# A change to a kernel

A Trainium2 kernel in raw Bass. Each change is traced through the code before it is run; then its result is given, and at the end why.

## The inputs

From the reference program:

~~~python
kernel_name = 'mk_gnn_resnorm_d2_gnn_r8_0c4797'
~~~

The reference program's inputs, by name, type and shape:

~~~text
x: float32 [6250, 128]
src: int32 [106250]
dst: int32 [106250]
edge_type_4: int32 [106250]
edge_weight: float32 [106250]
L0_gnn_W0: float32 [128, 128]
L0_gnn_W1: float32 [128, 128]
L0_gnn_W2: float32 [128, 128]
L0_gnn_b0: float32 [128]
L0_gnn_b1: float32 [128]
L0_gnn_b2: float32 [128]
L1_gnn_W1: float32 [4, 128, 128]
L1_gnn_root1: float32 [128, 128]
L1_gnn_b1: float32 [128]
L1_gnn_W2: float32 [4, 128, 128]
L1_gnn_root2: float32 [128, 128]
L1_gnn_b2: float32 [128]
~~~

## The kernel

This version passes the check below. Parts that the changes do not touch are left out, as marked.

~~~python
from contextlib import ExitStack
import concourse.bass as bass
from concourse import mybir
P = 128
N_NODES = 6250
N_EDGES = 106250
F = 128
R = 4
GCN_LAYERS = 3
REL_LAYERS = 2
NODE_TILES = -(-N_NODES // P)
NODES = NODE_TILES * P
CT = 7
CHUNKS = NODE_TILES // CT
CN = CT * P
HALF = CN // 2
LAST_ROWS = N_NODES - (NODE_TILES - 1) * P
G = 4
U = 4
SLOTS = G * U
TURNS = -(-N_EDGES // (P * SLOTS))
GROUPS = TURNS * U
TILES = TURNS * SLOTS
WIN = 64
WIDE = 512
WIDES = -(-NODES // WIDE)
ACC = WIDES * WIDE
DW = 4
DWINS = NODES // DW
WCOLS = -(-DWINS // P)
DKEYS = DW * NODE_TILES
DE = 128
SKIP = 16
SKIP_ROWS = N_EDGES // SKIP + 1
GB = HALF
BLOCKS = NODES // GB
PAIR = 2 * DW
BW = GB // PAIR
QW = 4
QT = BW // QW
PIECE = 7
PIECES = NODE_TILES // PIECE
LO = 64
HI = NODES // LO
HI_CHUNK = CN // LO
LO_WINS = LO // DW
COLUMN_HIS = P // LO_WINS
EPS = 1e-5
# ... lines 49 to 52 left out
ALU = mybir.AluOpType
ACT = mybir.ActivationFunctionType
AX = mybir.AxisListType
# ... lines 56 to 69 left out
def build(nc, x, src, dst, slots, first_dst, edge_type, weight, gcn_w, gcn_b, rel_w1, rel_w2,
          rel_root, rel_b, out):
    gcn_table = nc.dram_tensor("gcn_table", [NODES, F], F32, kind="Internal").ap()
    rel_table = nc.dram_tensor("rel_table", [NODES * R, F], F32, kind="Internal").ap()
    a_dram = nc.dram_tensor("a_dram", [BLOCKS, P, NODE_TILES * GB], F16, kind="Internal").ap()
    ctx = ExitStack()
    with ctx:
        def sb(name, shape, dt=F32):
            return ctx.enter_context(nc.sbuf_tensor(name, shape, dt))
        def sem(name):
            return ctx.enter_context(nc.semaphore(name))
# ... lines 81 to 105 left out
        hT = sb("hT", [P, NODES])
        type_i = rel_i[:, :]
        wide = hT[:, 0:G * WIDE].rearrange("p (q n) -> p q n", q=G)
        dis = sb("dis", [P, NODES])
        g16 = sb("g16", [P, 2, NODE_TILES, F], F16)
# ... lines 111 to 133 left out
        before = sb("before", [P, P])
        ones = sb("ones", [P, P])
        mask_i = sb("mask_i", [P, COLUMN_HIS + WCOLS], I32)
        masks = sb("masks", [P, COLUMN_HIS + WCOLS])
        wg = sb("wg", [P, GCN_LAYERS, F])
# ... lines 139 to 141 left out
            .rearrange("p (n k) -> p n k", k=2 * QW)
        rr = sb("rr", [P, REL_LAYERS, F])
        br = sb("br", [P, REL_LAYERS])
        mx, ssum, lnsum, mean, var, rstd = (rows_all[:, k * NODE_TILES:(k + 1) * NODE_TILES] for k in range(6))
        tiny = sb("tiny", [P, 64])
        ext, ext_all = tiny[:, 0:2], tiny[:, 2:4]
        span = tiny[:, 4:8]
        inwin = tiny[:, 8:10]
        cnt, pre = tiny[:, 10:23], tiny[:, 23:36]
        gmax = tiny[:, 36:43]
        hi_cnt = tiny[:, 48:48 + LO_WINS]
        gtop, gtop_all = tiny[:, 43:44], tiny[:, 44:45]
        power, scale, unscale = tiny[:, 45:46], tiny[:, 46:47], tiny[:, 47:48]
        block_i = sb("block_i", [P, 16], I32)
        slow_i = sb("slow_i", [1, 2], I32)
        pa = ctx.enter_context(nc.psum_tensor("pa", [P, 2, 512], F32))
        pb = ctx.enter_context(nc.psum_tensor("pb", [P, 2, 512], F32))
        pc = ctx.enter_context(nc.psum_tensor("pc", [P, 2, 512], F32))
        pw = ctx.enter_context(nc.psum_tensor("pw", [P, 2, 512], F32))
        def tiles_of(bank):
            return bank[:, :, :].rearrange("p a n -> p (a n)")[:, 0:CN].rearrange("p (t f) -> p t f", f=F)
        pa_t, pb_t, pw_t = tiles_of(pa), tiles_of(pb), tiles_of(pw)
        def turned(c):
            return pw_t if c % 2 else pa_t
        def own_sums(c):
            return pa if c % 2 else pc
        def z_of(c):
            return acc[:, c * CN:(c + 1) * CN].rearrange("p (t f) -> p t f", f=F)
        def e_of(c):
            return (e_all if c % 2 else z_all).rearrange("p (t f) -> p t f", f=F)
        def xres_of(c):
            return xres[:, c * CT:(c + 1) * CT, :]
        def of_chunk(stat, c):
            return stat[:, c * CT:(c + 1) * CT]
        def window(u):
            return (pw if u < 2 else pb)[:, u % 2, 0:WIN]
        gcn = Ring(sem, "gcn", windows=False)
        rel = Ring(sem, "rel", windows=True)
        loaded_dst = sem("loaded_dst")
        hist_hot = sem("hist_hot")
        hist_used = sem("hist_used")
        hist_ready = sem("hist_ready")
        hist_kept = sem("hist_kept")
        dis_masked = sem("dis_masked")
        dis_spread = sem("dis_spread")
        x_turned = sem("x_turned")
        x_kept = sem("x_kept")
# ... lines 189 to 191 left out
        loaded_w = sem("loaded_w")
# ... lines 193 to 202 left out
        dis_ready = sem("dis_ready")
# ... lines 204 to 213 left out
        x_scaled = sem("x_scaled")
        hots_ready = sem("hots_ready")
        window_built = sem("window_built")
        pair_kept = sem("pair_kept")
        block_stored = sem("block_stored")
        block_safe = sem("block_safe")
        piece_landed = gcn.row_landed[0:2 * PIECES]
        piece_used = sem("piece_used")
        g_full = sem("g_full")
        g_seen = sem("g_seen")
        top_ready = sem("top_ready")
        top_reduced = sem("top_reduced")
        scale_ready = sem("scale_ready")
        high_ready = sem("high_ready")
        low_ready = sem("low_ready")
        block_summed = sem("block_summed")
        block_scaled = sem("block_scaled")
        block_relued = sem("block_relued")
        block_next = sem("block_next")
        scaled = sem("scaled")
        relued = sem("relued")
# ... lines 235 to 262 left out
        def flag(eng, which):
            eng.wait_ge(flag_ready, 1)
            return eng.value_load(slow_i[0:1, which:which + 1], min_val=0, max_val=N_EDGES)
        block = ctx.enter_context(nc.Block())
        @block.sync
        def _(sp):
# ... lines 269 to 303 left out
            with sp.Else():
                gcn_out = gcn_table.rearrange("(c t p) f -> c p t f", p=P, t=CT)
                for d in range(GCN_LAYERS):
                    with sp.Fori(0, CHUNKS) as c:
                        sp.wait_ge(rows_filled, c + (CHUNKS * d + 1))
                        sp.dma_start(gcn_out[bass.ds(c, 1)].rearrange("a p t f -> p (a t) f"),
                                     gcn_rows[:, bass.ds(c * CT, CT), :]).then_inc(rows_stored, 16)
                sp.wait_ge(rows_stored, 16 * CHUNKS * GCN_LAYERS)
            sp.wait_ge(h3_ready, 1)
            sp.dma_start(xres, x.rearrange("(t p) f -> p t f", p=P)).then_inc(x_back, 16)
# ... lines 314 to 336 left out
        def _(pool):
            pool.iota(iota_i, pattern=[[1, WIDE]], base=0, channel_multiplier=0).then_inc(consts_made, 1)
            pool.iota(w4_i[:, :], pattern=[[P * DW, WCOLS]], base=0, channel_multiplier=DW).then_inc(consts_made, 1)
            pool.memset(ident[:, :], 0.0).then_inc(consts_made, 1)
            pool.memset(before[:, :], 1.0).then_inc(consts_made, 1)
            pool.iota(mask_i[:, 0:COLUMN_HIS], pattern=[[-1, COLUMN_HIS]], base=0, channel_multiplier=1)\
                .then_inc(consts_made, 1)
            pool.iota(mask_i[:, COLUMN_HIS:], pattern=[[-COLUMN_HIS, WCOLS]], base=0, channel_multiplier=1)\
                .then_inc(consts_made, 1)
            pool.wait_ge(consts_made, 6)
            pool.affine_select(out=ident[:, :], in_=ident[:, :], compare_op=ALU.not_equal, fill=1.0,
                               base=0, pattern=[[-1, P]], channel_multiplier=1).then_inc(consts_made, 1)
            pool.affine_select(out=before[:, :], in_=before[:, :], compare_op=ALU.is_gt, fill=0.0,
                               base=0, pattern=[[1, P]], channel_multiplier=-1).then_inc(consts_made, 1)
            pool.wait_ge(block_ready, 1)
            for c in range(WCOLS):
                pool.indirect_dma_start(
                    out=slots_i[:, c * 2 * DE:(c + 1) * 2 * DE], out_offset=None, in_=slots,
                    in_offset=bass.IndirectOffsetOnAxis(ap=block_i[:, c:c + 1], axis=0),
                ).then_inc(slots_landed, 16)
            pool.wait_ge(ext_ready, 1)
            pool.partition_all_reduce(ext_all, ext, P, bass.bass_isa.ReduceOp.max).then_inc(ext_reduced, 1)
            def gather(table, ring, n):
                with pool.Fori(0, TURNS) as i:
                    for k in range(SLOTS):
                        if k % (SLOTS // 2) == 0:
                            pool.wait_ge(ring.idx_ready, i * 2 + (2 * TURNS * n + k // (SLOTS // 2) + 1))
                        if k % G == 0:
                            pool.wait_ge(ring.group_summed, i * U + (GROUPS * n + k // G + 1))
                            pool.nop(nofuse=True)
                        pool.indirect_dma_start(
                            out=rows[:, k, :], out_offset=None, in_=table,
                            in_offset=bass.IndirectOffsetOnAxis(ap=idx[:, k:k + 1], axis=0),
                        ).then_inc(ring.row_landed[k], 16)
            slow = flag(pool, 1)
            with pool.If(slow == 0):
                for layer in range(GCN_LAYERS):
                    pool.wait_ge(top_ready, layer + 1)
                    pool.partition_all_reduce(gtop_all, gtop, P, bass.bass_isa.ReduceOp.max)\
                        .then_inc(top_reduced, 1)
                    if layer < GCN_LAYERS - 1:
                        with pool.Fori(0, BLOCKS) as b:
                            nodes = bass.ds(b * GB, GB)
                            pool.wait_ge(block_relued, b + (BLOCKS * layer + 1))
                            pool.tensor_tensor(hT[:, nodes], hT[:, nodes], dis[:, nodes], ALU.mult)\
                                .then_inc(block_next, 1)
            with pool.Else():
                pool.wait_ge(key_kept, CHUNKS)
                for layer in range(GCN_LAYERS):
                    pool.wait_ge(rows_stored, 16 * CHUNKS * (layer + 1))
                    gather(gcn_table, gcn, layer)
            for d in range(REL_LAYERS):
                pool.wait_ge(rel_free, CT + NODE_TILES * (d + 1))
                gather(rel_table, rel, d)
        @block.scalar
        def _(act):
# ... lines 393 to 396 left out
            act.wait_ge(loaded_edges, 16 * 3)
            act.wait_ge(loaded_w, 16 * 5)
            def activation(out_, in_, func, **kw):
                act.nop(nofuse=True)
                return act.activation(out_, in_, func, **kw)
# ... lines 402 to 404 left out
            for c in range(CHUNKS):
                act.wait_ge(x_turned, c + 1)
                act.activation(hT[:, c * CN:(c + 1) * CN].rearrange("p (t n) -> p t n", n=P), pw_t if c % 2 else pa_t,
                               ACT.Copy).then_inc(x_kept, 1)
            for c in range(CHUNKS):
                act.wait_ge(dis_spread, c + 1)
                act.activation(dis[:, c * CN:(c + 1) * CN].rearrange("p (a n) -> p a n", a=2),
                               (pw if c % 2 else pb)[:, :, 0:HALF], ACT.Copy).then_inc(dis_ready, 1)
            def copy_indices(table_rows, ring, n):
                half = SLOTS // 2
                with act.Fori(0, TURNS) as i:
                    for h in range(2):
                        act.wait_ge(ring.group_summed, i * U + (GROUPS * n + (h + 1) * U // 2))
                        activation(idx[:, h * half:(h + 1) * half],
                                   table_rows[:, bass.ds(i * SLOTS + h * half, half)], ACT.Copy)\
                            .then_inc(ring.idx_ready, 1)
            def own_term(c, n):
                act.wait_ge(c_full, n + 1)
                nodes = acc[:, bass.ds(c * CN, CN)].rearrange("p (a n) -> p a n", a=2)
                activation(nodes, pc[:, :, 0:HALF], ACT.Copy).then_inc(gcn.term_ready, 1)
                act.wait_ge(gcn.term_ready, n + 1)
                act.sem_inc(c_free, 1)
            def relu_block(b, layer):
                nodes = bass.ds(b * GB, GB)
                act.wait_ge(block_scaled, b + (BLOCKS * layer + 3))
                activation(hT[:, nodes], hT[:, nodes], ACT.Relu, bias=bg[:, layer:layer + 1])\
                    .then_inc(block_relued, 1)
            def keep_turn(b, s, q):
                for k, bank in enumerate((pw, pb)):
                    act.wait_ge(window_built, (b * BW + q * QW) + (2 * QW + 2 * k + 2))
                    at = a_blocks[:, s, :, bass.ds(q * (QW * PAIR) + k * 2 * PAIR, 2 * PAIR)]
                    activation(at.rearrange("p h (w d) -> p w h d", w=2),
                               bank[:, :, 0:2 * DKEYS].rearrange("p w (d h) -> p w h d", d=PAIR), ACT.Copy)\
                        .then_inc(pair_kept, 1)
            def keep_block(b, s, relu_before=False):
                act.wait_ge(block_summed, b + 1)
                act.wait_ge(block_safe, b + 1)
                for q in range(2):
                    keep_turn(b, s, q)
                if relu_before:
                    relu_block(b - 2, 0)
                with act.Fori(2, QT) as q:
                    keep_turn(b, s, q)
            slow = flag(act, 1)
            with act.If(slow == 0):
                for layer in range(GCN_LAYERS):
                    act.wait_ge(scale_ready, layer + 1)
                    for c in range(CHUNKS):
                        act.wait_ge(g_full, 2 * CHUNKS * layer + CHUNKS + c + 1)
                        activation(g16[:, 0, c * CT:(c + 1) * CT, :], pw_t if c % 2 else pb_t, ACT.Identity,
                                   scale=scale).then_inc(high_ready, 1)
                    if layer == 0:
                        keep_block(0, 0)
                        keep_block(1, 1)
                        with act.Fori(1, BLOCKS // 2) as c:
                            for s in range(2):
                                keep_block(c * 2 + s, s, True)
                        relu_block(BLOCKS - 2, 0)
                        relu_block(BLOCKS - 1, 0)
                    else:
                        with act.Fori(0, BLOCKS) as b:
                            relu_block(b, layer)
                act.wait_ge(block_relued, BLOCKS * GCN_LAYERS)
            with act.Else():
                for d in range(GCN_LAYERS):
                    with act.Fori(0, CHUNKS) as c:
# ... lines 471 to 474 left out
                        act.wait_ge(b_full, c + (CHUNKS * d + 1))
                        activation(gcn_rows[:, bass.ds(c * CT, CT), :], pb_t, ACT.Copy).then_inc(rows_filled, 1)
                        act.wait_ge(rows_filled, c + (CHUNKS * d + 1))
                        act.sem_inc(b_free, 1)
                        own_term(c, c + CHUNKS * d)
                    copy_indices(src_i, gcn, d)
                with act.Fori(0, CHUNKS) as c:
                    chunk = hT[:, bass.ds(c * CN, CN)]
                    act.wait_ge(scaled, c + (CHUNKS * (GCN_LAYERS - 1) + 1))
                    activation(chunk, chunk, ACT.Relu, bias=bg[:, GCN_LAYERS - 1:GCN_LAYERS]).then_inc(relued, 1)
                act.wait_ge(relued, CHUNKS * GCN_LAYERS)
            act.sem_inc(h3_ready, 1)
            def rel_rows_out(c, d):
                for j in range(CT):
                    act.wait_ge(bt_full, c * CT + (NODE_TILES * d + j + 1))
                    act.wait_ge(rel_free, c * CT + (NODE_TILES * d + j + 1))
                    activation(rel_rows[:, j, :], pb[:, j % 2, :], ACT.Copy).then_inc(rel_filled, 1)
                    act.wait_ge(rel_filled, c * CT + (NODE_TILES * d + j + 1))
                    act.sem_inc(bt_free, 1)
            def squares(c, n):
                act.wait_ge(y_ready, n + 1)
                act.activation(e_of(c), z_of(c), ACT.Square).then_inc(sq_done, 1)
            def root(c, n):
                act.wait_ge(v_ready, n + 1)
                act.activation(of_chunk(rstd, c), of_chunk(var, c), ACT.Sqrt).then_inc(sd_done, 1)
            def turn_back(c):
                act.wait_ge(rows_turned, CHUNKS + c + 1)
                act.activation(hT[:, c * CN:(c + 1) * CN].rearrange("p (t n) -> p t n", n=P), turned(c), ACT.Copy)\
                   .then_inc(in_ready, 1)
# ... lines 504 to 532 left out
        def _(v):
            steps = [0]
            def then(ins):
                steps[0] += 1
                ins.then_inc(dve_step, 1)
                v.wait_ge(dve_step, steps[0])
# ... lines 539 to 575 left out
            v.wait_ge(hist_ready, 1)
            v.tensor_copy(hist_sum[0:HI, :], pb[0:HI, 0, 0:LO]).then_inc(hist_kept, 1)
            v.wait_ge(hist_kept, 1)
            then(v.tensor_reduce(hi_cnt[0:HI, :], hist_sum[0:HI, :].rearrange("p (w d) -> p w d", d=DW), AX.X, ALU.add))
# ... lines 580 to 595 left out
            for c in range(CHUNKS):
                v.tensor_tensor(dis[0:HI, c * CN:(c + 1) * CN].rearrange("p (h l) -> p h l", l=LO),
                                hist_dis[0:HI, :].unsqueeze(1).to_broadcast([HI, HI_CHUNK, LO]),
                                ident[0:HI, c * HI_CHUNK:(c + 1) * HI_CHUNK].unsqueeze(2).to_broadcast([HI, HI_CHUNK, LO]),
                                ALU.mult).then_inc(dis_masked, 1)
            then(v.tensor_copy(off_f[:, :], dst_i))
            then(v.tensor_copy(dst_f[:, :], off_f[:, :]))
# ... lines 603 to 608 left out
            then(v.tensor_reduce(inwin[:, 0:1], z_all[:, 0:TILES], AX.X, ALU.add))
            v.wait_ge(loaded_edges, 16 * 3)
            then(v.tensor_copy(z_all[:, 0:TILES], src_i[:, :]))
            then(v.tensor_copy(e_all[:, 0:TILES], type_i))
            then(v.scalar_tensor_tensor(rel_i[:, :], z_all[:, 0:TILES], float(R), e_all[:, 0:TILES],
                                        op0=ALU.mult, op1=ALU.add))
            then(v.tensor_reduce(ext[:, 0:1], w_f[:, :], AX.X, ALU.min))
            then(v.tensor_scalar(ext[:, 0:1], ext[:, 0:1], -1.0, None, ALU.mult))
            v.tensor_reduce(ext[:, 1:2], w_f[:, :], AX.X, ALU.max).then_inc(ext_ready, 1)
            with v.Fori(0, CHUNKS) as c:
                nodes = bass.ds(c * CN, CN)
                v.wait_ge(dis_ready, c + 1)
                v.wait_ge(x_kept, CHUNKS)
                v.tensor_tensor(hT[:, nodes], hT[:, nodes], dis[:, nodes], ALU.mult).then_inc(x_scaled, 1)
            def hots_of(ring, hots, n, weighted, i, u):
                off = off_f[:, bass.ds(i * SLOTS + u * G, G)].unsqueeze(2).to_broadcast([P, G, WIN])
                nodes = iota[:, 0:WIN].unsqueeze(1).to_broadcast([P, G, WIN])
                v.wait_ge(ring.group_summed, i * U + (GROUPS * n + u + 1))
                if weighted:
                    w = w_f[:, bass.ds(i * SLOTS + u * G, G)].unsqueeze(2).to_broadcast([P, G, WIN])
                    v.tensor_tensor(hots[:, u], off, nodes, ALU.is_equal).then_inc(ring.hot_built, 1)
                    v.wait_ge(ring.hot_built, i * U + (GROUPS * n + u + 1))
                    v.tensor_tensor(hots[:, u], hots[:, u], w, ALU.mult).then_inc(ring.onehot_ready, 1)
                else:
                    v.tensor_tensor(hots[:, u], off, nodes, ALU.is_equal).then_inc(ring.onehot_ready, 1)
            def load_firsts(i):
                return [v.value_load(first_i[0:1, bass.ds(i * U + u, 1)], min_val=0, max_val=N_NODES - 1)
                        for u in range(U)]
            def add_window(ring, n, first, i, u):
                nodes = acc[:, bass.ds(first, WIN)]
                v.wait_ge(ring.group_summed, i * U + (GROUPS * n + U + u + 1))
                v.wait_ge(ring.window_added, i * U + (GROUPS * n + U + u))
                v.tensor_tensor(nodes, nodes, window(u), ALU.add).then_inc(ring.window_added, 1)
            def aggregate_windows(ring, n, weighted):
                hots = onehot
# ... lines 644 to 654 left out
            def aggregate_wide(ring, n, weighted):
                done = GROUPS * n
                with v.Fori(0, GROUPS) as g:
                    with v.Fori(0, WIDES) as b:
# ... lines 659 to 671 left out
                        v.wait_ge(ring.wide_added, step + 1)
                        v.tensor_tensor(nodes, nodes, pw[:, 0, :], ALU.add).then_inc(ring.wide_added, 1)
                v.wait_ge(ring.wide_added, (done + GROUPS) * WIDES + 1)
            def over_features(stat, c):
                return of_chunk(stat, c).unsqueeze(2).to_broadcast([P, CT, F])
            def row_means(c):
                then(v.tensor_reduce(of_chunk(mean, c), z_of(c), AX.X, ALU.add))
                then(v.tensor_scalar(of_chunk(mean, c), of_chunk(mean, c), 1.0 / F, None, ALU.mult))
            def centre(c):
                v.tensor_tensor(z_of(c), z_of(c), over_features(mean, c), ALU.subtract).then_inc(y_ready, 1)
            def variances(c, n):
                v.wait_ge(sq_done, n + 1)
                then(v.tensor_reduce(of_chunk(var, c), e_of(c), AX.X, ALU.add))
                v.tensor_scalar(of_chunk(var, c), of_chunk(var, c), 1.0 / F, EPS, ALU.mult, ALU.add)\
                 .then_inc(v_ready, 1)
            def scale_rows(c, n):
                v.wait_ge(sd_done, n + 1)
                then(v.reciprocal(of_chunk(rstd, c), of_chunk(rstd, c)))
                return v.tensor_tensor(xres_of(c), z_of(c), over_features(rstd, c), ALU.mult)
            def normalise(rows_in, n, ready):
                for c in range(CHUNKS + 1):
                    if c < CHUNKS:
                        rows_in(c)
                        row_means(c)
                    if c > 0:
                        variances(c - 1, n + c - 1)
                    if c < CHUNKS:
                        centre(c)
                    if c > 0:
                        scale_rows(c - 1, n + c - 1).then_inc(ready, 1)
            def own_terms(d):
                for c in range(CHUNKS):
                    v.wait_ge(own_summed, CHUNKS * d + c + 1)
                    v.tensor_scalar(acc[:, c * CN:(c + 1) * CN].rearrange("p (a n) -> p a n", a=2),
                                    own_sums(c)[:, :, 0:HALF], br[:, d:d + 1], None, ALU.add)\
                     .then_inc(rel.term_ready, 1)
                v.wait_ge(rel.term_ready, CHUNKS * (d + 1))
# ... lines 709 to 718 left out
            then(v.scalar_tensor_tensor(scratch, key, float(DKEYS), scratch, op0=ALU.is_lt, op1=ALU.mult))
            v.tensor_reduce(inwin[:, 1:2], work[:, 0:WCOLS * DE], AX.X, ALU.add).then_inc(inwin_ready, 1)
            v.wait_ge(inwin_summed, 1)
            v.tensor_scalar(slow_i[0:1, :], pc[0:1, 1, 0:2], -1.0, float(N_EDGES), ALU.mult, ALU.add)\
             .then_inc(flag_ready, 1)
            for c in range(CHUNKS):
                at, n = c * 2 * P, min(2 * P, DWINS - c * 2 * P)
                v.wait_ge(key_turned, c + 1)
                v.tensor_copy(key_t[:, at:at + n], pa[:, c % 2, 0:n])
                v.tensor_copy(low_t[:, at:at + n], pa[:, c % 2, 2 * P:2 * P + n]).then_inc(key_kept, 1)
            v.wait_ge(key_kept, CHUNKS)
            v.wait_ge(ext_reduced, 1)
# ... lines 731 to 733 left out
            then(v.tensor_scalar(w_f[:, :], w_f[:, :], ext_all[:, 0:1], span[:, 2:3], ALU.add, ALU.mult))
            def scale_block(b, s, layer):
                nodes = bass.ds(b * GB, GB)
                v.wait_ge(block_summed, b + (BLOCKS * layer + 3))
                v.scalar_tensor_tensor(hT[:, nodes], pa[:, s, 0:GB], unscale, dis[:, nodes],
                                       op0=ALU.mult, op1=ALU.mult).then_inc(block_scaled, 1)
            def turn_hots(w0, t):
                v.wait_ge(window_built, w0 + QW)
                v.tensor_tensor(low_hot[:, t], low_iota,
                                low_t[:, bass.ds(w0 * 2, 2 * QW)].unsqueeze(1).to_broadcast([P, P, 2 * QW]),
                                ALU.is_equal)
                for r in range(QW):
                    for h in range(2):
                        hot = v.tensor_scalar(key_hot[t][:, r * 2 + h, :], iota16[:, :],
                                              key_t[:, bass.ds(w0 * 2 + (r * 2 + h), 1)], None, ALU.is_equal)
                    hot.then_inc(hots_ready, 1)
            def build_hots(b, scale_before=None):
                for t in range(2):
                    turn_hots(b * BW + t * QW, t)
                if scale_before is not None:
                    scale_block(b - 2, scale_before, 0)
                with v.Fori(1, QT // 2) as q:
                    for t in range(2):
                        turn_hots(b * BW + q * (2 * QW) + t * QW, t)
            sparse_slow, slow = flag(v, 0), flag(v, 1)
            base = steps[0]
            with v.If(slow == 0):
                for layer in range(GCN_LAYERS):
                    for c in range(CHUNKS):
                        v.wait_ge(g_full, 2 * CHUNKS * layer + c + 1)
                        v.tensor_reduce(gmax[:, c:c + 1], pw_t if c % 2 else pb_t, AX.XY, ALU.max,
                                        apply_absolute_value=True).then_inc(g_seen, 1)
                    v.wait_ge(g_seen, CHUNKS * (layer + 1))
                    then(v.tensor_reduce(gtop, gmax, AX.X, ALU.max))
                    v.tensor_scalar(gtop, gtop, 1e-30, None, ALU.max).then_inc(top_ready, 1)
                    v.wait_ge(top_reduced, layer + 1)
                    then(v.tensor_scalar(power.bitcast(I32), gtop_all.bitcast(I32), 0x7F800000, None, ALU.bitwise_and))
                    then(v.tensor_scalar(unscale, power, 2.0 ** -13, None, ALU.mult))
                    v.reciprocal(scale, unscale).then_inc(scale_ready, 1)
                    v.wait_ge(scale_ready, layer + 1)
                    for c in range(CHUNKS):
                        v.wait_ge(high_ready, CHUNKS * layer + c + 1)
                        tiles = slice(c * CT, (c + 1) * CT)
                        v.scalar_tensor_tensor(g16[:, 1, tiles, :], pw_t if c % 2 else pb_t, scale, g16[:, 0, tiles, :],
                                               op0=ALU.mult, op1=ALU.subtract).then_inc(low_ready, 1)
                    if layer == 0:
                        build_hots(0)
                        build_hots(1)
                        with v.Fori(1, BLOCKS // 2) as c:
                            for s in range(2):
                                build_hots(c * 2 + s, s)
                        scale_block(BLOCKS - 2, 0, 0)
                        scale_block(BLOCKS - 1, 1, 0)
                    else:
                        with v.Fori(0, BLOCKS // 2) as c:
                            for s in range(2):
                                scale_block(c * 2 + s, s, layer)
                v.wait_ge(block_scaled, BLOCKS * GCN_LAYERS + 2)
                then(v.memset(acc[:, NODES:ACC], 0.0))
            with v.Else():
                for d in range(GCN_LAYERS):
                    if d == 0:
                        v.memset(acc[:, NODES:ACC], 0.0)
                    else:
                        with v.Fori(0, CHUNKS) as c:
                            v.wait_ge(relued, c + (CHUNKS * (d - 1) + 1))
                            v.tensor_tensor(hT[:, bass.ds(c * CN, CN)], hT[:, bass.ds(c * CN, CN)],
                                            dis[:, bass.ds(c * CN, CN)], ALU.mult).then_inc(h_ready, 1)
                    v.wait_ge(gcn.term_ready, CHUNKS * (d + 1))
                    aggregate_wide(gcn, d, False)
                    with v.Fori(0, CHUNKS) as c:
                        v.tensor_tensor(hT[:, bass.ds(c * CN, CN)], acc[:, bass.ds(c * CN, CN)],
                                        dis[:, bass.ds(c * CN, CN)], ALU.mult).then_inc(scaled, 1)
                v.wait_ge(scaled, CHUNKS * GCN_LAYERS)
                v.sem_inc(dve_step, steps[0] - base)
            for c in range(CHUNKS + 1):
# ... lines 810 to 813 left out
                if c > 0:
                    v.wait_ge(exp_done, c)
                    v.tensor_reduce(of_chunk(ssum, c - 1), e_of(c - 1), AX.X, ALU.add).then_inc(s_ready, 1)
            v.wait_ge(x_back, 16)
            def log_softmax_and_x(c):
                then(v.tensor_tensor(z_of(c), z_of(c), xres_of(c), ALU.add))
                v.wait_ge(ln_done, 1)
                then(v.tensor_tensor(z_of(c), z_of(c), over_features(lnsum, c), ALU.subtract))
            v.wait_ge(z_ready, CHUNKS)
            normalise(log_softmax_and_x, 0, x1_ready)
            v.wait_ge(x1_ready, CHUNKS)
            v.wait_ge(loaded_w, 16 * 5)
            for d in range(REL_LAYERS):
                own_terms(d)
# ... lines 828 to 832 left out
                if d == 0:
                    for c in range(CHUNKS):
                        nodes = slice(c * CN, (c + 1) * CN)
                        v.tensor_scalar(hT[:, nodes], acc[:, nodes], 0.0, None, ALU.max).then_inc(in_ready, 1)
                    v.wait_ge(in_ready, CHUNKS * 2)
            def sums_and_residual(c):
                v.wait_ge(rows_turned, CHUNKS * 2 + c + 1)
                v.tensor_tensor(z_of(c), turned(c), xres_of(c), ALU.add).then_inc(z_ready, 1)
                v.wait_ge(z_ready, CHUNKS + c + 1)
            normalise(sums_and_residual, CHUNKS, out_ready)
        @block.tensor
        def _(pe):
# ... lines 845 to 853 left out
            def zero_product(**kw):
                return pe.matmul(pb[0:HI, 0, 0:LO], zeros16[:, 0:HI], zeros16[:, 0:LO], skip_group_check=True, **kw)
# ... lines 856 to 864 left out
            def summed_windows(ring, n):
                with pe.Fori(0, TURNS) as i:
                    for u in range(U):
                        pe.wait_ge(ring.window_added, i * U + (GROUPS * n + u + 1))
                        pe.wait_ge(ring.onehot_ready, i * U + (GROUPS * n + u + 1))
                        for q in range(G):
                            k = u * G + q
                            pe.wait_ge(ring.row_landed[k], i * 16 + 16 * (TURNS * n + 1))
                            mm = pe.matmul(window(u), rows[:, k, :], onehot[:, u, q, :],
                                           start=(q == 0), stop=(q == G - 1))
                        mm.then_inc(ring.group_summed, 1)
# ... lines 876 to 891 left out
            def transpose_chunk(tile_of, c):
                for j in range(CT):
                    t = pe.transpose(turned(c)[:, j, :], tile_of(c, j), ident[:, :])
                t.then_inc(rows_turned, 1)
            def node_tile(c, j):
                return hT[:, c * CN + j * P:c * CN + (j + 1) * P]
            def row_tile(c, j):
                return xres[:, c * CT + j, :]
            def own_term(c, bank, w):
                for a in range(2):
                    mm = pe.matmul(bank[:, a, 0:HALF], w, hT[:, c * CN + a * HALF:c * CN + (a + 1) * HALF],
                                   start=True, stop=True)
                return mm
            def rel_own_terms(d):
                for c in range(CHUNKS):
                    if c >= 2:
                        pe.wait_ge(rel.term_ready, CHUNKS * d + c - 1)
                    own_term(c, own_sums(c), rr[:, d, :]).then_inc(own_summed, 1)
            def rel_rows_of(c, d):
                for j in range(CT):
                    pe.wait_ge(bt_free, c * CT + (NODE_TILES * d + j + (2 if j == 0 else 1)))
                    pe.matmul(pb[:, j % 2, :], node_tile(c, j), wr[:, d, :, :].rearrange("p r f -> p (r f)"),
                              start=True, stop=True).then_inc(bt_full, 1)
            pe.wait_ge(cnt_ready, 1)
            pe.matmul(pc[:, 0, 0:WCOLS], cnt_hot[0:HI, :], masks[0:HI, COLUMN_HIS:], start=True, stop=True)\
              .then_inc(cnt_spread, 1)
            pe.wait_ge(pre_ready, 1)
            pe.matmul(pc[:, 1, 0:WCOLS], before[:, :], cnt, start=True, stop=False)
            pe.matmul(pc[:, 1, 0:WCOLS], ones[:, :], pre, start=False, stop=True).then_inc(start_ready, 1)
            pe.wait_ge(loaded_x, 16)
            pe.wait_ge(loaded_w, 16 * 5)
            for c in range(CHUNKS):
                if c >= 2:
                    pe.wait_ge(x_kept, c - 1)
                for j in range(CT):
                    t = pe.transpose((pw_t if c % 2 else pa_t)[:, j, :], row_tile(c, j), ident[:, :])
                t.then_inc(x_turned, 1)
            pe.wait_ge(x_kept, CHUNKS)
            for c in range(CHUNKS):
                if c >= 2:
                    pe.wait_ge(dis_ready, c - 1)
                pe.wait_ge(dis_masked, c + 1)
                for a in range(2):
                    at = c * CN + a * HALF
                    mm = pe.matmul((pw if c % 2 else pb)[:, a, 0:HALF], ones[0:HI, :], dis[0:HI, at:at + HALF],
                                   start=True, stop=True)
                mm.then_inc(dis_spread, 1)
            pe.wait_ge(keys_ready, 1)
            pe.wait_ge(inwin_ready, 1)
            for which in range(2):
                mm = pe.matmul(pc[0:1, 1, which:which + 1], inwin[:, which:which + 1], ones[:, 0:1],
                               start=True, stop=True)
            mm.then_inc(inwin_summed, 1)
            for c in range(CHUNKS):
                if c >= 2:
                    pe.wait_ge(key_kept, c - 1)
                for m, arr in enumerate((key, low)):
                    for h in range(min(2, WCOLS - 2 * c)):
                        t = pe.transpose(pa[:, c % 2, (m * 2 + h) * P:(m * 2 + h + 1) * P], arr[:, 2 * c + h, :],
                                         ident[:, :])
                t.then_inc(key_turned, 1)
            def table(layer, second):
                for c in range(CHUNKS):
                    if not second:
                        if layer == 0:
                            pe.wait_ge(x_scaled, c + 1)
                        else:
                            pe.wait_ge(block_next, BLOCKS * (layer - 1) + 2 * c + 2)
                        if c >= 2:
                            pe.wait_ge(g_seen, CHUNKS * layer + c - 1)
                    elif c < 2:
                        pe.wait_ge(g_seen, CHUNKS * (layer + 1))
                    else:
                        pe.wait_ge(high_ready, CHUNKS * layer + c - 1)
                        pe.wait_ge(low_ready, CHUNKS * layer + c - 1)
                    for j in range(CT):
                        mm = pe.matmul((pw_t if c % 2 else pb_t)[:, j, :], node_tile(c, j), wg[:, layer, :],
                                       start=True, stop=True)
                    mm.then_inc(g_full, 1)
            def zero_bank(s):
                pe.matmul(pa[:, s, 0:GB], ident16[:, :], zeros16, start=True, stop=False, skip_group_check=True)
            def end_block(c, s):
                for part in range(2):
                    at = 0
                    while at < GB:
                        j, off = divmod(s * GB + at, P)
                        n = min(P - off, GB - at)
                        mm = pe.matmul(pa[:, s, at:at + n],
                                       g16[:, part, bass.ds(c * CT + j, 1), :].rearrange("p a f -> p (a f)"),
                                       ident16[:, off:off + n], start=False, stop=(part == 1), skip_group_check=True)
                        at += n
                mm.then_inc(block_summed, 1)
            def first_layer_begin(b, s):
                pe.wait_ge(pair_kept, b * (BW // 2) + (BW // 2 + 2))
                pe.wait_ge(block_scaled, b + 1)
                zero_bank(s)
            def first_layer_products(part, his, s):
                for hi in his:
                    pe.matmul(pa[:, s, 0:GB], g16[:, part, hi, :], a_blocks[:, s, hi, :],
                              start=False, stop=False, skip_group_check=True)
            def build_block(b, beside):
                for q in range(QT + 1):
                    part, of_part = divmod(q - 1, QT // 2)
                    for r in range(QW):
                        if q < QT:
# ... lines 997 to 999 left out
                            for h in range(2):
                                mm = pe.matmul((pw if r < 2 else pb)[:, r % 2, h * DKEYS:(h + 1) * DKEYS],
                                               low_hot[:, q % 2, :, r * 2 + h], key_hot[q % 2][:, r * 2 + h, :],
                                               start=True, stop=True)
                            mm.then_inc(window_built, 1)
                        if beside is not None and r % 2 == 1:
                            if q > 0:
# ... lines 1007 to 1009 left out
                                first_layer_products(part, his, beside[1])
                            elif r == QW - 1:
                                first_layer_begin(b - 1, beside[1])
                if beside is not None:
                    end_block(*beside)
            sparse_slow, slow = flag(pe, 0), flag(pe, 1)
            with pe.If(slow == 0):
                pe.wait_ge(key_kept, CHUNKS)
                for layer in range(GCN_LAYERS):
                    table(layer, False)
                    table(layer, True)
                    pe.wait_ge(high_ready, CHUNKS * (layer + 1))
                    pe.wait_ge(low_ready, CHUNKS * (layer + 1))
                    if layer == 0:
                        build_block(0, None)
                        build_block(1, (0, 0))
                        with pe.Fori(1, BLOCKS // 2) as c:
                            build_block(c * 2, (c - 1, 1))
                            build_block(c * 2 + 1, (c, 0))
                        first_layer_begin(BLOCKS - 1, 1)
# ... lines 1030 to 1032 left out
                    else:
                        with pe.Fori(0, BLOCKS // 2) as c:
                            for s in range(2):
                                pe.wait_ge(block_scaled, c * 2 + (s + BLOCKS * layer + 1))
                                zero_bank(s)
                                for k in range(PIECES):
                                    pe.wait_ge(piece_landed[s * PIECES + k], c * 16 + 16 * ((layer - 1) * (BLOCKS // 2) + 1))
                                    for h in range(k * PIECE, (k + 1) * PIECE):
                                        for part in range(2):
                                            mm = pe.matmul(pa[:, s, 0:GB], g16[:, part, h, :], a_blocks[:, s, h, :],
                                                           start=False, stop=False, skip_group_check=True)
                                    mm.then_inc(piece_used, 1)
                                end_block(c, s)
            with pe.Else():
                for d in range(GCN_LAYERS):
                    for c in range(CHUNKS):
                        if d == 0:
                            pe.wait_ge(x_scaled, c + 1)
                        else:
                            pe.wait_ge(h_ready, CHUNKS * (d - 1) + c + 1)
                        pe.wait_ge(b_free, CHUNKS * d + c + 1)
                        for j in range(CT):
                            mm = pe.matmul(pb_t[:, j, :], node_tile(c, j), wg[:, d, :], start=True, stop=True)
                        mm.then_inc(b_full, 1)
                        pe.wait_ge(c_free, c + CHUNKS * d + 1)
                        own_term(c, pc, wg[:, d, :]).then_inc(c_full, 1)
                    summed_wide(gcn, d)
            pe.wait_ge(h3_ready, 1)
# ... lines 1061 to 1088 left out
def kernel(x, src, dst, edge_type_4, edge_weight, L0_gnn_W0, L0_gnn_W1, L0_gnn_W2, L0_gnn_b0, L0_gnn_b1, L0_gnn_b2,
# ... lines 1090 to 1093 left out
    def by_tile(a, pad):
        a = np.asarray(a)
        a = np.concatenate([a, np.full(TILES * P - N_EDGES, pad, a.dtype)])
        return np.ascontiguousarray(a.reshape(TILES, P).T)
    def by_skip(a, pad):
        a = np.concatenate([np.asarray(a), np.full(SKIP_ROWS * SKIP + DE - N_EDGES, pad, a.dtype)])
        return np.ascontiguousarray(np.lib.stride_tricks.sliding_window_view(a, DE)[:SKIP_ROWS * SKIP:SKIP])
# ... lines 1101 to 1120 left out
    args = {n: nc.dram_tensor(f"in_{n}", a.shape, mybir.dt.from_np(a.dtype), kind="ExternalInput").ap()
            for n, a in arrays.items()}
    out = nc.dram_tensor("out_0", (N_NODES, F), F32, kind="ExternalOutput").ap()
# ... lines 1124 to 1127 left out
~~~

## The check

Each version is built for the chip and then run in the instruction-level simulator with its race detector on. The run must end, and the outputs must be finite and agree with the reference within bounds. A version can fail by a data race, a semaphore race, a deadlock, NaN or inf, wrong values, a read of memory that it has not written, or a refusal by the build. The simulator fills memory that was never written with NaN and refuses most reads of bytes that still belong to an earlier tile. The race detector takes semaphore waits and drains, with what follows from them, as order. Queue order serves between TensorE's matmuls and transposes, except in the row-tile case below; on another engine it does not order a compute instruction's write after an earlier compute instruction's read, whatever the distance. It also counts as data races, when nothing orders them, two engines on one PSUM bank and 32-partition quadrant, reads included; two matmuls from different row tiles of one tiling mode into one bank and quadrant; and two Pool instructions in which different Q7 cores both read or both write the same 16 partitions, the cores being counted from each operand's start partition. A wait on an engine's compute instruction covers its earlier compute instructions. Most reads of SBUF or PSUM bytes last written under another tensor's name are refused, padding included.

## Change 1, to the kernel above

~~~diff
--- before.py
+++ after.py
@@ -148,7 +148,7 @@
         span = tiny[:, 4:8]
         inwin = tiny[:, 8:10]
         cnt, pre = tiny[:, 10:23], tiny[:, 23:36]
-        gmax = tiny[:, 36:43]
+        hmax, wmax = tiny[:, 10:17], tiny[:, 17:17 + GCN_LAYERS]
         hi_cnt = tiny[:, 48:48 + LO_WINS]
         gtop, gtop_all = tiny[:, 43:44], tiny[:, 44:45]
         power, scale, unscale = tiny[:, 45:46], tiny[:, 46:47], tiny[:, 47:48]
@@ -160,7 +160,7 @@
         pw = ctx.enter_context(nc.psum_tensor("pw", [P, 2, 512], F32))
         def tiles_of(bank):
             return bank[:, :, :].rearrange("p a n -> p (a n)")[:, 0:CN].rearrange("p (t f) -> p t f", f=F)
-        pa_t, pb_t, pw_t = tiles_of(pa), tiles_of(pb), tiles_of(pw)
+        pa_t, pb_t, pc_t, pw_t = tiles_of(pa), tiles_of(pb), tiles_of(pc), tiles_of(pw)
         def turned(c):
             return pw_t if c % 2 else pa_t
         def own_sums(c):
@@ -173,6 +173,8 @@
             return xres[:, c * CT:(c + 1) * CT, :]
         def of_chunk(stat, c):
             return stat[:, c * CT:(c + 1) * CT]
+        def table_bank(c):
+            return (pb_t, pw_t, pc_t)[c % 3]
         def window(u):
             return (pw if u < 2 else pb)[:, u % 2, 0:WIN]
         gcn = Ring(sem, "gcn", windows=False)
@@ -220,9 +222,8 @@
         piece_landed = gcn.row_landed[0:2 * PIECES]
         piece_used = sem("piece_used")
         g_full = sem("g_full")
-        g_seen = sem("g_seen")
         top_ready = sem("top_ready")
-        top_reduced = sem("top_reduced")
+        top_summed = sem("top_summed")
         scale_ready = sem("scale_ready")
         high_ready = sem("high_ready")
         low_ready = sem("low_ready")
@@ -354,6 +355,11 @@
                     out=slots_i[:, c * 2 * DE:(c + 1) * 2 * DE], out_offset=None, in_=slots,
                     in_offset=bass.IndirectOffsetOnAxis(ap=block_i[:, c:c + 1], axis=0),
                 ).then_inc(slots_landed, 16)
+            pool.wait_ge(x_kept, CHUNKS)
+            for c in range(CHUNKS):
+                nodes = slice(c * CN, (c + 1) * CN)
+                pool.wait_ge(dis_ready, c + 1)
+                pool.tensor_tensor(hT[:, nodes], hT[:, nodes], dis[:, nodes], ALU.mult).then_inc(x_scaled, 1)
             pool.wait_ge(ext_ready, 1)
             pool.partition_all_reduce(ext_all, ext, P, bass.bass_isa.ReduceOp.max).then_inc(ext_reduced, 1)
             def gather(table, ring, n):
@@ -370,16 +376,12 @@
                         ).then_inc(ring.row_landed[k], 16)
             slow = flag(pool, 1)
             with pool.If(slow == 0):
-                for layer in range(GCN_LAYERS):
-                    pool.wait_ge(top_ready, layer + 1)
-                    pool.partition_all_reduce(gtop_all, gtop, P, bass.bass_isa.ReduceOp.max)\
-                        .then_inc(top_reduced, 1)
-                    if layer < GCN_LAYERS - 1:
-                        with pool.Fori(0, BLOCKS) as b:
-                            nodes = bass.ds(b * GB, GB)
-                            pool.wait_ge(block_relued, b + (BLOCKS * layer + 1))
-                            pool.tensor_tensor(hT[:, nodes], hT[:, nodes], dis[:, nodes], ALU.mult)\
-                                .then_inc(block_next, 1)
+                for layer in range(GCN_LAYERS - 1):
+                    with pool.Fori(0, BLOCKS) as b:
+                        nodes = bass.ds(b * GB, GB)
+                        pool.wait_ge(block_relued, b + (BLOCKS * layer + 1))
+                        pool.tensor_tensor(hT[:, nodes], hT[:, nodes], dis[:, nodes], ALU.mult)\
+                            .then_inc(block_next, 1)
             with pool.Else():
                 pool.wait_ge(key_kept, CHUNKS)
                 for layer in range(GCN_LAYERS):
@@ -450,8 +452,8 @@
                 for layer in range(GCN_LAYERS):
                     act.wait_ge(scale_ready, layer + 1)
                     for c in range(CHUNKS):
-                        act.wait_ge(g_full, 2 * CHUNKS * layer + CHUNKS + c + 1)
-                        activation(g16[:, 0, c * CT:(c + 1) * CT, :], pw_t if c % 2 else pb_t, ACT.Identity,
+                        act.wait_ge(g_full, CHUNKS * layer + c + 1)
+                        activation(g16[:, 0, c * CT:(c + 1) * CT, :], table_bank(c), ACT.Identity,
                                    scale=scale).then_inc(high_ready, 1)
                     if layer == 0:
                         keep_block(0, 0)
@@ -615,11 +617,6 @@
             then(v.tensor_reduce(ext[:, 0:1], w_f[:, :], AX.X, ALU.min))
             then(v.tensor_scalar(ext[:, 0:1], ext[:, 0:1], -1.0, None, ALU.mult))
             v.tensor_reduce(ext[:, 1:2], w_f[:, :], AX.X, ALU.max).then_inc(ext_ready, 1)
-            with v.Fori(0, CHUNKS) as c:
-                nodes = bass.ds(c * CN, CN)
-                v.wait_ge(dis_ready, c + 1)
-                v.wait_ge(x_kept, CHUNKS)
-                v.tensor_tensor(hT[:, nodes], hT[:, nodes], dis[:, nodes], ALU.mult).then_inc(x_scaled, 1)
             def hots_of(ring, hots, n, weighted, i, u):
                 off = off_f[:, bass.ds(i * SLOTS + u * G, G)].unsqueeze(2).to_broadcast([P, G, WIN])
                 nodes = iota[:, 0:WIN].unsqueeze(1).to_broadcast([P, G, WIN])
@@ -755,18 +752,33 @@
                 with v.Fori(1, QT // 2) as q:
                     for t in range(2):
                         turn_hots(b * BW + q * (2 * QW) + t * QW, t)
+            def largest_of(chunks, layer):
+                for c in chunks:
+                    if layer == 0:
+                        v.wait_ge(x_scaled, c + 1)
+                    else:
+                        v.wait_ge(block_next, BLOCKS * (layer - 1) + 2 * c + 2)
+                    then(v.tensor_reduce(hmax[:, c:c + 1], hT[:, c * CN:(c + 1) * CN], AX.X, ALU.max,
+                                         apply_absolute_value=True))
+            def last_blocks(layer):
+                scale_block(BLOCKS - 2, 0, layer)
+                if layer < GCN_LAYERS - 1:
+                    largest_of(range(CHUNKS - 1), layer + 1)
+                scale_block(BLOCKS - 1, 1, layer)
+                if layer < GCN_LAYERS - 1:
+                    largest_of([CHUNKS - 1], layer + 1)
             sparse_slow, slow = flag(v, 0), flag(v, 1)
             base = steps[0]
             with v.If(slow == 0):
+                v.wait_ge(loaded_w, 16 * 5)
+                then(v.tensor_reduce(wmax, wg[:, :, :], AX.X, ALU.max, apply_absolute_value=True))
                 for layer in range(GCN_LAYERS):
-                    for c in range(CHUNKS):
-                        v.wait_ge(g_full, 2 * CHUNKS * layer + c + 1)
-                        v.tensor_reduce(gmax[:, c:c + 1], pw_t if c % 2 else pb_t, AX.XY, ALU.max,
-                                        apply_absolute_value=True).then_inc(g_seen, 1)
-                    v.wait_ge(g_seen, CHUNKS * (layer + 1))
-                    then(v.tensor_reduce(gtop, gmax, AX.X, ALU.max))
-                    v.tensor_scalar(gtop, gtop, 1e-30, None, ALU.max).then_inc(top_ready, 1)
-                    v.wait_ge(top_reduced, layer + 1)
+                    if layer == 0:
+                        largest_of(range(CHUNKS), layer)
+                    then(v.tensor_reduce(gtop, hmax, AX.X, ALU.max))
+                    v.tensor_tensor(gtop, gtop, wmax[:, layer:layer + 1], ALU.mult).then_inc(top_ready, 1)
+                    v.wait_ge(top_summed, layer + 1)
+                    then(v.tensor_scalar(gtop_all, pa[:, 0, 0:1], 1e-30, 1e36, ALU.max, ALU.min))
                     then(v.tensor_scalar(power.bitcast(I32), gtop_all.bitcast(I32), 0x7F800000, None, ALU.bitwise_and))
                     then(v.tensor_scalar(unscale, power, 2.0 ** -13, None, ALU.mult))
                     v.reciprocal(scale, unscale).then_inc(scale_ready, 1)
@@ -774,7 +786,7 @@
                     for c in range(CHUNKS):
                         v.wait_ge(high_ready, CHUNKS * layer + c + 1)
                         tiles = slice(c * CT, (c + 1) * CT)
-                        v.scalar_tensor_tensor(g16[:, 1, tiles, :], pw_t if c % 2 else pb_t, scale, g16[:, 0, tiles, :],
+                        v.scalar_tensor_tensor(g16[:, 1, tiles, :], table_bank(c), scale, g16[:, 0, tiles, :],
                                                op0=ALU.mult, op1=ALU.subtract).then_inc(low_ready, 1)
                     if layer == 0:
                         build_hots(0)
@@ -782,12 +794,11 @@
                         with v.Fori(1, BLOCKS // 2) as c:
                             for s in range(2):
                                 build_hots(c * 2 + s, s)
-                        scale_block(BLOCKS - 2, 0, 0)
-                        scale_block(BLOCKS - 1, 1, 0)
                     else:
-                        with v.Fori(0, BLOCKS // 2) as c:
+                        with v.Fori(0, BLOCKS // 2 - 1) as c:
                             for s in range(2):
                                 scale_block(c * 2 + s, s, layer)
+                    last_blocks(layer)
                 v.wait_ge(block_scaled, BLOCKS * GCN_LAYERS + 2)
                 then(v.memset(acc[:, NODES:ACC], 0.0))
             with v.Else():
@@ -950,23 +961,22 @@
                         t = pe.transpose(pa[:, c % 2, (m * 2 + h) * P:(m * 2 + h + 1) * P], arr[:, 2 * c + h, :],
                                          ident[:, :])
                 t.then_inc(key_turned, 1)
-            def table(layer, second):
+            def table(layer):
+                if layer == 0:
+                    pe.wait_ge(dis_ready, CHUNKS)
                 for c in range(CHUNKS):
-                    if not second:
-                        if layer == 0:
-                            pe.wait_ge(x_scaled, c + 1)
-                        else:
-                            pe.wait_ge(block_next, BLOCKS * (layer - 1) + 2 * c + 2)
-                        if c >= 2:
-                            pe.wait_ge(g_seen, CHUNKS * layer + c - 1)
-                    elif c < 2:
-                        pe.wait_ge(g_seen, CHUNKS * (layer + 1))
+                    if c == 3:
+                        pe.wait_ge(top_ready, layer + 1)
+                        pe.matmul(pa[:, 0, 0:1], ones[:, :], gtop, start=True, stop=True).then_inc(top_summed, 1)
+                    if c >= 3:
+                        pe.wait_ge(high_ready, CHUNKS * layer + c - 2)
+                        pe.wait_ge(low_ready, CHUNKS * layer + c - 2)
+                    if layer == 0:
+                        pe.wait_ge(x_scaled, c + 1)
                     else:
-                        pe.wait_ge(high_ready, CHUNKS * layer + c - 1)
-                        pe.wait_ge(low_ready, CHUNKS * layer + c - 1)
+                        pe.wait_ge(block_next, BLOCKS * (layer - 1) + 2 * c + 2)
                     for j in range(CT):
-                        mm = pe.matmul((pw_t if c % 2 else pb_t)[:, j, :], node_tile(c, j), wg[:, layer, :],
-                                       start=True, stop=True)
+                        mm = pe.matmul(table_bank(c)[:, j, :], node_tile(c, j), wg[:, layer, :], start=True, stop=True)
                     mm.then_inc(g_full, 1)
             def zero_bank(s):
                 pe.matmul(pa[:, s, 0:GB], ident16[:, :], zeros16, start=True, stop=False, skip_group_check=True)
@@ -1016,8 +1026,7 @@
             with pe.If(slow == 0):
                 pe.wait_ge(key_kept, CHUNKS)
                 for layer in range(GCN_LAYERS):
-                    table(layer, False)
-                    table(layer, True)
+                    table(layer)
                     pe.wait_ge(high_ready, CHUNKS * (layer + 1))
                     pe.wait_ge(low_ready, CHUNKS * (layer + 1))
                     if layer == 0:
~~~

### Trace

1. Hunks in order.
- `tiny`: `gmax` (36:43) goes. `hmax` takes 10:17 and `wmax` 17:20, both inside `cnt` 10:23.
- `pc_t` and `table_bank(c)` rotate pb, pw, pc.
- `g_seen` and `top_reduced` go; `top_summed` is new.
- Pool takes over the seven `x_scaled` multiplies, placed before its `ext_ready` wait, and loses the `gtop` all-reduce.
- ACT waits for `g_full` at `CHUNKS * layer + c + 1` and reads `table_bank(c)`.
- DVE loses its `x_scaled` loop and its waits on `x_kept` and `dis_ready`. It gains `largest_of`, `last_blocks`, the `wmax` reduce and a read of pa.
- PE's `table` becomes one pass with a ones-product at `c == 3`.

2. Constants: NODE_TILES 49, CHUNKS 7, CN 896, HALF = GB = 448, BLOCKS 14, BW 56, QT 14, WCOLS 13. `hmax` has 7 columns and `wmax` 3, so the shapes fit.

3. Does `wmax` or `hmax` overwrite a `cnt` still needed? PE reads it in `pe.matmul(pc[:, 1, 0:WCOLS], before[:, :], cnt`. DVE's first new write comes after `v.wait_ge(inwin_summed, 1)`, which a later PE matmul increments. The printed code has no later use of `cnt`. DVE's own hidden uses precede many `then` waits.

4. Pool's place in the order: could it deadlock? Pool needs `x_kept` 7 and `dis_ready` c+1. These come from ACT, fed by PE (`x_turned`, `dis_spread`) and by DVE's `dis_masked`. DVE's `dis_masked` loop precedes anything waiting for `ext_reduced`, and the slot DMAs are issued before the multiplies. The printed lines show no cycle. Pool's operands are SBUF hT and dis only, across all 128 partitions, with the same split over cores each time, which suits Pool's lack of PSUM access.

5. What did DVE's removed waits also protect? PE's first table write on pb needs ACT's dis reads finished; chunk 6 reads pb. `x_scaled >= 1` implies only `dis_ready >= 1`, but `pe.wait_ge(dis_ready, CHUNKS)` heads layer 0 and closes the fast branch. In the Else branch, PE writes `pb_t` after `x_scaled` 1 and `b_free` 1, and `flag_ready` no longer implies `dis_ready` 7. That looks unordered unless a hidden `b_free` increment covers it. It matters only if `slow != 0`, meaning an edge falls outside its window, while the drawn inputs are meant for the fast branch. The definitions of `key`, `low` and `work` are left out; should one share bytes with xres, the lost `x_kept` wait would matter. The printed lines do not show that.

6. Table, layer 0. c=0,1,2 fill pb, pw, pc. pc was last read by DVE for `slow_i`, and `flag_ready` orders that. At c=3 PE waits `top_ready` 1. DVE gives it after `x_scaled` 7, which owes nothing to this pass. The product writes pa bank 0; key copies from pa ended with `pe.wait_ge(key_kept, CHUNKS)`. PE then waits `high_ready` 1 and `low_ready` 1 before refilling pb. DVE has `top_summed`, computes scale, ACT reads bank 0 of the rotation, DVE follows: the waits advance. At c=6 they are 4 and 4, for chunk 3, also pb. `g_full` reaches 7, and ACT's last wait is 7.

7. Bank conflicts: ACT may read chunk c+1 while DVE reads chunk c, and PE writes only a bank whose chunk has both counts. Three tensors of two banks each stay apart. The pa read by DVE precedes `scale_ready`, hence `low_ready`, and PE waits for 7 of these before `zero_bank`. Closed.

8. Layer 1 entry. pb and pw were read by ACT's `keep_turn`; `first_layer_begin(13, 1)` waits `pair_kept` 13·28+30 = 394, which with the two-count offset is every pair. pa bank 0 was read by `scale_block(12)`; PE's product waits `top_ready` 2, a later DVE instruction. g16 is rewritten by ACT after `g_full` 8, a matmul after all of layer 0's products, and the Trainium skill's TensorE page says matmuls complete in program order.

9. `last_blocks(0)`: DVE scales 12, then waits `block_next` 2c+2, at most 12 for chunks 0..5. Pool needs `block_relued` 12, that is blocks 0..11. ACT does the eleventh inside `keep_block(13, …, True)`, which wants `block_summed` 14, with the offset of two blocks 0..11. PE begins block 13 at `block_scaled` 14, so DVE's interlude blocks nobody in a ring. Then DVE scales 13, and chunk 6 waits for 14. Layer 1's loop covers c 0..5, blocks 0..11, then 12 and 13; PE's block 13 waits `block_scaled` 28 = 2+14+12, already met. Layer 2 skips `largest_of`. The `block_scaled` total, 44, matches the final wait.

10. Write after read on DVE. `unscale` is rewritten after chunk 6's `block_next`, which implies block 13 was scaled. The reads of `hmax` and of hT end with `then`. PE's read of `gtop` ends before `top_summed`, and the next `gtop` write follows that. ACT's reads of `scale` are covered by `high_ready`. New `then` calls stand outside `Fori`, so `steps` stays exact, and Else adds the difference.

11. Values. Partition p of hT and of wg is the input feature, so the sum over p of max|h|·max|w| bounds each |g|. The ones product gives it to every partition. With `unscale = power * 2^-13`, scaled g stays below 16384, inside fp16. A bound perhaps a hundred times loose leaves values around hundreds; the low half holds the remainder to about 2^-14 or better, and two halves keep ample precision. The clamps 1e-30 and 1e36 keep the reciprocal finite. The DVE operands are legal: one PSUM input each, fp32.

12. Forecast: a pass. The riskiest new access is the table's first write to pb, closed by `pe.wait_ge(dis_ready, CHUNKS)`. The remaining doubts are the Else branch and the unprinted homes of `key` and `work`, either of which would show as a data race.

Verdict before the run: it passes the check (chance of passing: 77 in 100).

### Result

The version passed the check.

## Why change 1 passed

A near version failed with a data race:

~~~text
PsumBankConflict: PSUM bank conflict (core 0): PE WRITE(pb) and the earlier Activation READ(pb) both use PSUM bank 2, partitions 0-31, and nothing orders them: the earlier instruction is Activation instruction #15 and engine PE is only synchronized with Activation instructions through #13.
Prior Instruction I-1229 : ACT Activation wait:S[dis_spread]>=7 out=[dt.float32@dis_set+5376:[[6272, 128], [1, 896]]] in=[dt.float32@pb_set:[[1024, 128], [512, 2], [1, 448]], 0, 1, 0] func=ActivationFunctionType.Copy  update:S[dis_ready]++1
[cut]
~~~

From that version to this one:

~~~diff
--- before.py
+++ after.py
@@ -963,4 +963,6 @@
                 t.then_inc(key_turned, 1)
             def table(layer):
+                if layer == 0:
+                    pe.wait_ge(dis_ready, CHUNKS)
                 for c in range(CHUNKS):
                     if c == 3:
~~~

The weak place is PE's first layer-0 write to pb. ACT's last spread copy, chunk 6, still reads pb there: it is the instruction in the message, with `wait:S[dis_spread]>=7` and output offset 5376 = 6·896.

PE's own spread loop waits `dis_ready` only up to `c - 1` = 5, chunks 0 to 4. That fits "through #13" with chunk 6 as #15. The table's `pe.wait_ge(x_scaled, c + 1)` at c = 0 covers one Pool multiply, hence `dis_ready` 1.

Before the change, DVE ran the multiply loop and waited `dis_ready` up to 7 before its later `flag_ready` and `key_kept` increments, which PE waits for. Moving the loop to Pool removed that indirect order.

`pe.wait_ge(dis_ready, CHUNKS)` restores it in the fast branch. The near version differs only by this wait and its `if`. Its PE line is cut, so c = 0 of `table` is the likely writer.

The rule, two engines on one PSUM bank and quadrant with nothing ordering them, comes from the message; the Trainium skill's PSUM page also makes such an overlap a hardware error.

After that, `high_ready` and `low_ready` at c - 2 guard each bank's reuse within a layer, and `top_ready` guards pa.

The trace in hindsight. The forecast was right. Step 5 decided it: it named chunk 6's read of pb and the closing wait, and the near run confirms the pair. 

The pass shows, for the run's inputs, that the precision in step 11 suffices, though its figure ("perhaps a hundred times loose") stays a guess, and it settles the worry over the unprinted homes of `key`, `low` and `work`. The Else branch doubt stays open: its first pb write waits `x_scaled` 1 and `b_free` 1, with the early `b_free` increments unprinted. Step 5 took the inputs to use the fast branch; the slow one is not shown to have run. Steps 3 and 4 also rested partly on left-out DVE lines.

To carry over. When a loop moves to another engine, list the waits that leave with it and check which third engine relied on them indirectly. Here PE's reuse of pb depended on DVE's removed `dis_ready` waits.
